# A change to a kernel

A Trainium2 kernel in raw Bass. Each change is traced through the code before it is run; then its result is given, and at the end why.

## The inputs

From the reference program:

~~~python
kernel_name = 'mk_gnn_ffn_d4_gnn_r8_fc1d30'
~~~

The reference program's inputs, by name, type and shape:

~~~text
x: float32 [512, 512]
src: int32 [8704]
dst: int32 [8704]
edge_attr_2: float32 [8704, 2]
edge_weight: float32 [8704]
L0_gnn_Wq: float32 [512, 512]
L0_gnn_bq: float32 [512]
L0_gnn_Wk: float32 [512, 512]
L0_gnn_bk: float32 [512]
L0_gnn_Wv: float32 [512, 512]
L0_gnn_bv: float32 [512]
L0_gnn_Wo: float32 [512, 512]
L0_gnn_bo: float32 [512]
L0_ffn_ln1_g: float32 [512]
L0_ffn_ln1_b: float32 [512]
L0_ffn_Wq: float32 [512, 512]
L0_ffn_bq: float32 [512]
L0_ffn_Wk: float32 [512, 512]
L0_ffn_bk: float32 [512]
L0_ffn_Wv: float32 [512, 512]
L0_ffn_bv: float32 [512]
L0_ffn_Wo: float32 [512, 512]
L0_ffn_bo: float32 [512]
L0_ffn_gate_W: float32 [512, 8]
L0_ffn_gate_b: float32 [8]
L0_ffn_W1: float32 [8, 512, 2048]
L0_ffn_b1: float32 [8, 2048]
L0_ffn_W2: float32 [8, 2048, 512]
L0_ffn_b2: float32 [8, 512]
L1_gnn_Wl: float32 [3, 512, 512]
L1_gnn_bl: float32 [3, 512]
L1_gnn_Wr: float32 [3, 512, 512]
L1_gnn_br: float32 [3, 512]
L1_gnn_We: float32 [3, 2, 512]
L1_gnn_att: float32 [3, 512]
L1_gnn_b_out: float32 [3, 512]
L1_gnn_gamma: float32 [3, 512]
L1_gnn_beta: float32 [3, 512]
L1_ffn_ln_g: float32 [512]
L1_ffn_ln_b: float32 [512]
L1_ffn_attn_w: float32 [512, 512]
L1_ffn_attn_b: float32 [512]
L1_ffn_gate_w: float32 [8, 512]
L1_ffn_fc1_w: float32 [8, 2048, 512]
L1_ffn_fc1_b: float32 [8, 2048]
L1_ffn_fc2_w: float32 [8, 512, 2048]
L1_ffn_fc2_b: float32 [8, 512]
L1_ffn_next_w: float32 [512, 512]
L1_ffn_next_b: float32 [512]
L2_gnn_weight: float32 [512, 512]
L2_gnn_bias: float32 [512]
L2_ffn_gate_w: float32 [512, 16]
L2_ffn_w1: float32 [16, 512, 256]
L2_ffn_b1: float32 [16, 256]
L2_ffn_w2: float32 [16, 256, 512]
L2_ffn_b2: float32 [16, 512]
L2_ffn_sw1: float32 [512, 256]
L2_ffn_sb1: float32 [256]
L2_ffn_sw2: float32 [256, 512]
L2_ffn_sb2: float32 [512]
L3_gnn_gate_W: float32 [512, 4]
L3_gnn_gate_b: float32 [4]
L3_gnn_Wl: float32 [4, 2, 512, 512]
L3_gnn_bl: float32 [4, 2, 512]
L3_gnn_Wr: float32 [4, 2, 512, 512]
L3_ffn_router_w: float32 [8, 512]
L3_ffn_w_gate: float32 [8, 512, 1024]
L3_ffn_w_up: float32 [8, 512, 1024]
L3_ffn_w_down: float32 [8, 1024, 512]
~~~

## The kernel

This version passes the check below. Parts that the changes do not touch are left out, as marked.

~~~python
from contextlib import ExitStack
import concourse.bass as bass
import numpy as np
from concourse import mybir
F32 = mybir.dt.float32
F16 = mybir.dt.float16
BF16 = mybir.dt.bfloat16
I32 = mybir.dt.int32
U32 = mybir.dt.uint32
F32R = mybir.dt.float32r
ALU = mybir.AluOpType
ACT = mybir.ActivationFunctionType
AX = mybir.AxisListType
P = 128
N = 512
D = 512
T = N // P
EDGES = 8704
ET = EDGES // P
EB = ET + T
EA = EB + T
# ... lines 22 to 24 left out
EXPERTS = 8
NEG = -1e30
EPS = 1e-5
FAR = 2.0 ** 50
# ... lines 29 to 36 left out
class Ticker:
    def __init__(self, sem):
        self.sem, self.base = sem, 0
    def at(self, n):
        return self.base + n
# ... lines 42 to 47 left out
    def link(self, ins):
        self.n += 1
        ins.then_inc(self.t.sem, 1)
        self.eng.wait_ge(self.t.sem, self.t.at(self.n) + self.loop)
# ... lines 52 to 57 left out
def bcast(v, n=P):
    return v.rearrange("(a d) -> a d", a=1).to_broadcast([n, v.shape[0]])
def sb(c, k, name, shape, dt=F32, side=None):
    k.uid += 1
    return c.enter_context(k.nc.sbuf_tensor(f"{name}_{k.uid}", shape, dt, side=side))
# ... lines 63 to 71 left out
    for ticker, n in pairs:
# ... lines 73 to 129 left out
        ch = Chain(v, k.dve_step)
# ... lines 131 to 210 left out
def split3(v, ch, parts, value, rest):
    ch.link(v.tensor_copy(parts[0], value))
    ch.link(v.tensor_tensor(rest, value, parts[0], ALU.subtract))
    ch.link(v.tensor_copy(parts[1], rest))
    ch.link(v.tensor_tensor(rest, rest, parts[1], ALU.subtract))
    return v.tensor_copy(parts[2], rest)
# ... lines 217 to 220 left out
class Adjacency:
# ... lines 222 to 229 left out
    def run(self, edges, early):
        k = self.k
        with ExitStack() as c:
            parts = sb(c, k, "parts", [P, ET, 7], BF16)
            rest = sb(c, k, "rest", [P, ET, 2])
            oh_s, oh_d = [[sb(c, k, n, [P, N], BF16) for _ in range(self.AHEAD)] for n in ("oh_s", "oh_d")]
            stats, mv = sb(c, k, "stats", [P, T, 6]), sb(c, k, "mv", [P, T, 2])
# ... lines 237 to 361 left out
def layernorm(k, x, rows, cols, gain=None, relu=False, early=None, gain_loaded=None):
    nc = k.nc
    with ExitStack() as c:
        stats = sb(c, k, "stats", [P, T, 6])
# ... lines 366 to 420 left out
    def __init__(self, k, c, x, rows, cols, gain=None, gain_loaded=None):
        self.k, self.x, self.rows, self.cols, self.gain, self.gain_loaded = k, x, rows, cols, gain, gain_loaded
        self.stats, self.root, self.normed, self.turned, self.cols_v, self.cols_a = signals(
            c, k, "norm_stats", "norm_root", "normed_rows", "norm_turned", "norm_cols_v", "norm_cols_a")
        self.st, self.mv, self.rstd = sb(c, k, "stats", [P, T, 6]), sb(c, k, "mv", [P, T, 2]), sb(c, k, "rstd", [P, T])
    def vector(self, v):
        k, x, rows, mv, rstd, gain = self.k, self.x, self.rows, self.mv, self.rstd, self.gain
        ch = Chain(v, k.dve_step)
# ... lines 429 to 473 left out
def mm_rows(pe, k, bank, cols, w, start=True, stop=True):
# ... lines 475 to 479 left out
def mm_cols(pe, k, bank, w, cols, start=True, stop=True):
# ... lines 481 to 485 left out
def attention(k, w, mask, base, out, more=None, counts=None, edges=None):
# ... lines 487 to 489 left out
    with ExitStack() as c:
        W = [sb(c, k, f"w{j}", [P, T, D]) for j in range(4)]
# ... lines 492 to 494 left out
        E = sb(c, k, "e", [P, 4, 2, N])
# ... lines 496 to 680 left out
class Routing:
    def __init__(self, k, c, cols, gate, bias, width, how, choices):
        self.k, self.cols, self.gate, self.bias, self.width, self.how = k, cols, gate, bias, width, how
# ... lines 684 to 690 left out
        self.at = sb(c, k, "at", [P, T, 8], U32)
# ... lines 692 to 698 left out
    def tensor(self, pe, bank=0):
        k, width = self.k, self.width
        pe.wait_ge(k.gate_loaded.sem, k.gate_loaded.at(32 if self.bias is not None else 16))
# ... lines 702 to 711 left out
        lg, mx, sm, top, at, atf, masks, wt = (self.lg, self.mx, self.sm, self.top, self.at, self.atf, self.masks,
                                               self.wt)
        ch = Chain(v, k.dve_step)
# ... lines 715 to 753 left out
    def scalar(self, a, bank=0):
        k = self.k
        a.wait_ge(k.gate_mm.sem, k.gate_mm.at(1))
        a.activation(self.logits_at[0:self.width, :], k.ps[0:self.width, bank, :], ACT.Copy).then_inc(k.gate_rows.sem, 1)
# ... lines 758 to 765 left out
class RoutedFfn:
    def __init__(self, k, c, r, norm, granules, w, hidden, gated, spread, result, beside=None, spare=None, y=None):
# ... lines 768 to 771 left out
        self.kept = [Ticker(k.c.enter_context(k.nc.semaphore(f"ffn_kept{granules}_{u}"))) for u in range(2)]
# ... lines 773 to 816 left out
    def first_weights(self, sp, g, e):
# ... lines 818 to 821 left out
        for at, ticker in ((0, k.ffn_first[u]), (half, k.ffn_second[u])):
            for q, m in enumerate((w["Wg"], w["Wu"]) if self.gated else (w["W1"],)):
                sp.dma_start(self.W1[u][q][:, :, at:at + half], m[bass.ds(e, 1)].rearrange(
                    "a (k p) n -> p (a k) n", p=P)[:, :, at:at + half]).then_inc(ticker.sem, 16)
# ... lines 826 to 959 left out
    def scalar(self, a):
# ... lines 961 to 964 left out
        def step(g):
# ... lines 966 to 968 left out
            for q in range(quads):
                a.wait_ge(k.ffn_mm.sem, k.ffn_mm.at(quads * g + q + 1))
                if self.gated:
# ... lines 972 to 974 left out
                    if q == quads - 1:
# ... lines 976 to 978 left out
                        a.activation(self.y[u], k.ps[:, 5 + u, :], ACT.Copy).then_inc(k.ffn_y.sem, 1)
# ... lines 980 to 1002 left out
        ch = Chain(v, k.dve_step)
# ... lines 1004 to 1009 left out
        n_e, before = k.ps[:, 2, 0:EXPERTS], k.ones[:, 0:EXPERTS]
# ... lines 1011 to 1032 left out
        ch = Chain(v, k.dve_step)
# ... lines 1034 to 1102 left out
        ch = Chain(v, k.dve_step)
# ... lines 1104 to 1123 left out
    def pool(self, gp):
# ... lines 1125 to 1136 left out
        first = EXPERTS - 1
# ... lines 1138 to 1145 left out
        if self.beside is not None:
            for q in range(self.quads):
                gp.wait_ge(k.ffn_hidden.sem, k.ffn_hidden.at(self.quads * first + q + 1))
# ... lines 1149 to 1151 left out
        last = gp.value_load(self.own_i[0:1, G + 1:G + 2], min_val=first, max_val=G - 1)
# ... lines 1153 to 1155 left out
        self.further(gp, last, first, G - 1, keep, after)
# ... lines 1157 to 1162 left out
    def run(self):
# ... lines 1164 to 1184 left out
        done(*[(t[u], n * halves[u]) for t, n in zip((k.ffn_first, k.ffn_second, k.ffn_third),
                                                      self.counts()) for u in range(2)],
             (self.first_places, 1), *[(x, 1) for x in (self.last_placed, self.last_turned, self.last_cols)],
             (self.last_added, T), (self.summed, 0 if self.out is None else T),
             (k.stored[0], 0 if self.out is None else 16 * T), (k.ffn_tok[0], 16 * (halves[0] - 1)), (k.ffn_tok[1], 16 * halves[1]),
             *[(k.ffn_back[q][t], 16) for q in range(choices) for t in range(T)],
             (k.emptied, 16 * (G - 1)), (k.chosen, 1), (k.ranks, 1), (k.placed_tokens, 1), (k.owned, 1),
             (k.ffn_sent, 16 * T * choices), (k.ffn_turned, G), (k.ffn_cols, G), (k.ffn_mm, quads * G),
             (k.ffn_hidden, quads * G), (k.ffn_out, G), (k.ffn_y, G), (k.ffn_act, quads * G if self.gated else 0))
class Gat:
# ... lines 1195 to 1214 stand in the diff
             "tile_cols", "aggregated")
        self.oht, self.pen = [sb(c, k, n, [P, EA * P], BF16) for n in ("oht", "pen")]
        spare = ahead.spare
        self.eaT = spare[:, 4096:4096 + self.QUADS * P // 2].bitcast(BF16)
        self.we = spare[:, 5312:5312 + 3 * D // 2].bitcast(BF16).rearrange("p (l n) -> p l n", l=3)
        self.pick = sb(c, k, "pick", [P, EA, T])
        self.dst_far = sb(c, k, "dst_far", [P, EA])
# ... lines 1222 to 1228 left out
        self.eac, self.L, self.sdot, self.me = [sb(c, k, n, [P, EA]) for n in ("eac", "L", "sdot", "me")]
# ... lines 1230 to 1234 left out
        room = ahead.room
# ... lines 1236 to 1238 left out
        self.r = [room[:, 4096 + u * D:4096 + (u + 1) * D] for u in range(QUAD)]
        weights = [room[:, 0:3072]] * 2 + [self.oht[:, 0:6144].bitcast(F32)]
        self.os, self.dh, self.dl = [[[w[:, b + u * n // 2:b + (u + 1) * n // 2].bitcast(F16) for u in range(DEEP)]
                                      for w in weights] for b, n in ((0, N), (DEEP * N // 2, P), (DEEP * (N + P) // 2, P))]
        tiles = [room[:, 5120:7168]] * 2 + [self.pen[:, 0:2 * T * N].bitcast(F32)]
        self.A = [[w[:, t * N:(t + 1) * N] for t in range(T)] for w in tiles]
# ... lines 1245 to 1252 stand in the diff
        self.own_f = room[:, 9472:9472 + EA]
        self.w_in, self.w_rest, self.w_br = room[0:72, 9664:9728], room[0:72, 9728:9792], room[0:24, 9888:9952]
        self.w3 = [room[0:72, 9792 + 32 * q:9824 + 32 * q].bitcast(BF16) for q in range(3)]
    def at(self, words, i, width):
        if i < T:
            return width * i
        x, s = words[i // WORD], 2 * (i % WORD) - {P: 0, D: 2}[width]
        return (x >> s if s > 0 else x << -s if s < 0 else x) & (width * (T - 1))
    def words(self, eng, first=0, last=EW):
        return [eng.value_load(self.k.words[0:1, w:w + 1], min_val=0, max_val=P * T ** WORD - 1)
                for w in range(first, last)]
    def layer_in(self, sp, l):
        k = self.k
        for j, m in enumerate(("L1_gnn_Wl", "L1_gnn_Wr")):
            if l:
                done_with = (self.xl_done, self.xr_done)[j]
# ... lines 1269 to 1272 left out
        for dst, m in ((self.bl, k.i["L1_gnn_bl"][l]),
                       (self.b_out, k.i["L1_gnn_b_out"][l]), (self.web[:, 0, :], k.i["L1_gnn_We"][l, 0]),
                       (self.web[:, 1, :], k.i["L1_gnn_We"][l, 1])):
            sp.dma_start(dst, bcast(m)).then_inc(self.vectors.sem, 16)
    def gains_in(self, sp, l):
        k = self.k
        for j, m in enumerate(("L1_gnn_gamma", "L1_gnn_beta")):
            sp.dma_start(self.gain[:, j, :], bcast(k.i[m][l])).then_inc(self.gain_rows.sem, 16)
            if l < self.LAYERS - 1:
                sp.dma_start(self.gain_c[:, j, :], k.i[("gat_gc", "gat_bc")[j]][l]).then_inc(self.gain_cols.sem, 16)
    def sync(self, sp):
        k = self.k
        for to, m in ((self.w_in[0:24, :], "L1_gnn_bl"), (self.w_br, "L1_gnn_br")):
            sp.dma_start(to, k.i[m].rearrange("l (a n) -> (l a) n", n=64)).then_inc(self.we_in.sem, 16)
        sp.dma_start(self.w_in[24:72, :], k.i["L1_gnn_We"].rearrange("l c (a n) -> (l c a) n", n=64)
# ... lines 1288 to 1293 stand in the diff
        sp.wait_ge(self.we_stored.sem, self.we_stored.at(48))
        for g in range(4):
            for j, q in enumerate((0, 1, 0, 2, 0, 1)):
                sp.dma_start(self.we[32 * g + 2 * j:32 * g + 2 * j + 2, :, :],
                             k.we_d[q, 3 * D:9 * D].rearrange("(l c n) -> c l n", l=3, c=2)
                             ).then_inc(self.we_loaded.sem, 16)
            sp.dma_start(self.we[32 * g + 12:32 * g + 15, :, :], k.we_d[:, 0:3 * D].rearrange("q (l n) -> q l n", l=3)
                         ).then_inc(self.we_loaded.sem, 16)
        for l in range(self.LAYERS):
            for t in range(T):
                sp.wait_ge(self.rows_ready.sem, self.rows_ready.at(T * l + t + 1))
                sp.dma_start(k.xl_d[t * P:(t + 1) * P, :], self.XL[:, t, :]).then_inc(self.rows_stored.sem, 16)
# ... lines 1306 to 1311 left out
            if l < self.LAYERS - 1:
                sp.dma_start(self.att, bcast(k.i["L1_gnn_att"][l + 1])).then_inc(self.vectors.sem, 16)
        sp.wait_ge(self.product.sem, self.product.at(EA * self.LAYERS))
        sp.wait_ge(self.linear.sem, self.linear.at(self.QUADS * self.LAYERS))
        self.ahead.first(sp)
    def pool(self, gp):
        k = self.k
        gp.memset(self.eap[:, :, 15:32], 0.0)
        gp.memset(self.eap[:, :, 12:15], 1.0).then_inc(k.pool_step.sem, 1)
        for l in range(self.LAYERS):
# ... lines 1322 to 1327 stand in the diff
                gp.indirect_dma_start(self.G[:, u, :], None, k.xl_d,
                                      bass.IndirectOffsetOnAxis(ap=k.src_i[:, i:i + 1].bitcast(U32), axis=0)
                                      ).then_inc(k.pool_slot[u].sem, 16)
    def landed(self, eng, l, i):
# ... lines 1332 to 1337 left out
    def tensor(self, pe):
        k = self.k
        pe.wait_ge(self.dst_out.sem, self.dst_out.at(1))
        pe.transpose(k.psb[0:EA, 7, 0:P], self.dstb, k.identb[:]).then_inc(self.dst_turned.sem, 1)
# ... lines 1342 to 1349 left out
    def turn_rows(self, pe, l, t):
        k = self.k
        pe.wait_ge(self.normed.sem, self.normed.at(T * l + t + 1))
        if l:
            pe.wait_ge(self.tile_cols.sem, self.tile_cols.at(T * l))
        for f in range(T):
# ... lines 1356 to 1385 stand in the diff
        pe.wait_ge(self.matrix[0].sem, self.matrix[0].at(16 * (l + 1)))
        for t in range(T):
            for f in range(T):
                if t == 0:
                    pe.wait_ge(self.cols.sem, self.cols.at(T * l + f + 1))
# ... lines 1391 to 1404 stand in the diff
                              start=(f == 0), stop=(f == T - 1))
            m.then_inc(self.xr_done.sem, 1)
    def edge_products(self, pe, l):
        k = self.k
        words = self.words(pe)
        pe.wait_ge(self.rows_ready.sem, self.rows_ready.at(T * (l + 1)))
        if l == 0:
            pe.wait_ge(self.we_loaded.sem, self.we_loaded.at(16 * 28))
        for two in range(0, EA, 2):
            for i in (two, two + 1):
# ... lines 1415 to 1422 left out
                pe.matmul(k.ps[:, (i + T) % DEEP, :], self.eaT[32 * g:32 * g + 15, q * P:(q + 1) * P],
# ... lines 1424 to 1492 left out
    def scalar(self, a):
# ... lines 1494 to 1496 left out
        a.wait_ge(self.dst_turned.sem, self.dst_turned.at(1))
        a.activation(self.dstT[0:EA, :], k.psb[0:EA, 7, 0:P], ACT.Copy).then_inc(self.dst_rows.sem, 1)
        for l in range(self.LAYERS):
            if l:
                a.wait_ge(self.gain_cols.sem, self.gain_cols.at(32 * l))
            for f in range(T):
                a.wait_ge(self.turned.sem, self.turned.at(T * l + f + 1))
                if l:
                    m = a.activation(k.NT[:, f, :], k.ps[:, f, :], ACT.Relu, scale=self.gain_c[:, 0, f:f + 1],
                                     bias=self.gain_c[:, 1, f:f + 1])
                else:
                    m = a.activation(k.NT[:, f, :], k.ps[:, f, :], ACT.Copy)
                m.then_inc(self.cols.sem, 1)
            for t in range(T):
# ... lines 1511 to 1527 stand in the diff
            for i in range(EA):
                if i >= DEEP:
                    a.wait_ge(self.added.sem, self.added.at(EA * l + i - DEEP + 1))
                a.activation(self.dh[l][i % DEEP], self.pen[:, i * P:(i + 1) * P], ACT.Relu, scale=-1.0,
                             bias=self.L[:, i:i + 1]).then_inc(self.high.sem, 1)
            a.wait_ge(self.added.sem, self.added.at(EA * (l + 1)))
            for t in range(T):
                a.activation(self.A[l][t], k.ps[:, T + t, :], ACT.Copy, accum_out=self.den[:, t:t + 1]
                             ).then_inc(self.tile_out.sem, 1)
            for t in range(T):
                self.roots(a, l + 1, t)
    def roots(self, a, n, t):
# ... lines 1540 to 1562 stand in the diff
        for t in range(T):
            last = v.bn_stats(self.st[:, t, :], k.X[:, t, :])
        ch.link(last)
        for t in range(T):
            v.bn_aggr(self.mv[:, t, :], self.st[:, t, :]).then_inc(self.stats.sem, 1)
        v.memset(self.XL[:, :, D + 1:ROW], 0.0)
        self.edges.unpack(v, ch)
        v.tensor_copy(self.dstb, k.dst_f[:]).then_inc(self.dst_out.sem, 1)
        for t in range(T):
            self.normalise(v, 0, t, k.X)
        self.tables(v)
        for l in range(self.LAYERS):
            self.biases(v, l)
            self.edge_logits(v, l, self.source_rows(v, l))
            self.edge_weights(v, l)
            self.gather_up(v, l)
        ch.close()
    def normalise(self, v, n, t, rows):
        v.wait_ge(self.root.sem, self.root.at(T * n + t + 1))
        self.ch.link(v.reciprocal(self.rstd[:, t:t + 1], self.rstd[:, t:t + 1]))
        v.tensor_scalar(self.k.N[:, t, :], rows[:, t, :], self.mv[:, t, 0:1], self.rstd[:, t:t + 1],
# ... lines 1584 to 1592 stand in the diff
        v.wait_ge(self.we_in.sem, self.we_in.at(48))
        ch.link(v.tensor_tensor(self.w_in[0:24, :], self.w_in[0:24, :], self.w_br, ALU.add))
        split3(v, ch, self.w3, self.w_in, self.w_rest).then_inc(self.we_split.sem, 1)
        ch.link(v.tensor_copy(self.own_f, k.own[:]))
# ... lines 1597 to 1607 stand in the diff
        for q in range(2):
            last = v.scalar_tensor_tensor(self.xr[:, q, :], self.web[:, q, :], 0.2, self.att, ALU.mult, ALU.mult,
                                          accum_out=self.wc[:, q:q + 1])
        ch.link(last)
        v.tensor_scalar(self.att8, self.att, 0.8, None, ALU.mult)
        v.tensor_tensor(self.b_out, self.b_out, self.bl, ALU.add)
        ch.link(v.tensor_scalar(self.eac[:], k.ea[:, :, 0], self.wc[:, 0:1], None, ALU.mult))
        ch.link(v.memset(self.M[:], -NEG))
        ch.link(v.scalar_tensor_tensor(self.eac[:], k.ea[:, :, 1], self.wc[:, 1:2], self.eac[:], ALU.mult, ALU.add))
    def base(self, v, l, step):
        k, ch = self.k, self.ch
        if step == 0:
            v.wait_ge(self.turned.sem, self.turned.at(T * (l + 1)))
            if l:
                v.wait_ge(self.gain_rows.sem, self.gain_rows.at(32 * l))
# ... lines 1623 to 1633 left out
    def source_rows(self, v, l):
        k, ch = self.k, self.ch
# ... lines 1636 to 1644 left out
        for t in range(T):
            bank, parts = k.ps[:, t, :], [self.XP[:, q, t, :] for q in range(2)]
            v.wait_ge(self.xr_done.sem, self.xr_done.at(T * l + t + 1))
# ... lines 1648 to 1652 left out
    def edge_logits(self, v, l, words):
# ... lines 1654 to 1668 left out
        def logits(i):
            v.wait_ge(self.dotted.sem, self.dotted.at(EA * l + i))
            v.wait_ge(self.linear.sem, self.linear.at(self.QUADS * l + i // QUAD))
            v.tensor_tensor(self.L[:, i - QUAD:i], self.part[:], self.sdot[:, i - QUAD:i], ALU.add
                            ).then_inc(self.logit.sem, 1)
        def lowest(i):
            at = self.at(words, i, P)
            v.wait_ge(self.logit.sem, self.logit.at(self.QUADS * l + i // QUAD + 1))
            if l == 0:
                v.wait_ge(self.pens.sem, self.pens.at(i + 1))
# ... lines 1679 to 1704 left out
    def edge_weights(self, v, l):
        k, ch, h = self.k, self.ch, EA // 2
# ... lines 1707 to 1709 left out
        split3(v, ch, [self.mp[:, :, q] for q in range(3)], self.mc[:], self.mrest[:]).then_inc(self.low_parts.sem, 1)
# ... lines 1711 to 1722 left out
        v.tensor_scalar(self.L[:], self.L[:], 0.0, None, ALU.min).then_inc(self.shifted.sem, 1)
# ... lines 1724 to 1727 left out
        v.tensor_copy(self.L[:], self.hi16[:]).then_inc(self.halves.sem, 1)
        ch.link(v.scalar_tensor_tensor(self.me[:], self.me[:], EX_SCALE, self.hi16[:], ALU.mult, ALU.subtract))
        for i in range(EA):
# ... lines 1731 to 1734 left out
            v.tensor_scalar(self.dl[l][i % DEEP], k.ramp[:, 0:P], k.dst_f[:, i:i + 1], self.me[:, i:i + 1],
                            ALU.is_equal, ALU.mult).then_inc(self.chosen.sem, 1)
    def gather_up(self, v, l):
        k, ch = self.k, self.ch
# ... lines 1739 to 1744 left out
        for t in range(T):
# ... lines 1746 to 1749 left out
            v.bn_aggr(self.mv[:, t, :], self.st[:, t, :]).then_inc(self.stats.sem, 1)
# ... lines 1751 to 1753 left out
    def finish(self, v, l, t):
        k, ch, rows = self.k, self.ch, self.k.N[:, t, :]
# ... lines 1756 to 1758 left out
        if t == 0:
            v.wait_ge(self.gain_rows.sem, self.gain_rows.at(32 * (l + 1)))
        ch.link(v.scalar_tensor_tensor(rows, rows, self.mv[:, t, 0:1], self.gain[:, 0, :], ALU.subtract, ALU.mult))
        v.wait_ge(self.root.sem, self.root.at(T * (l + 1) + t + 1))
        ch.link(v.reciprocal(self.rstd[:, t:t + 1], self.rstd[:, t:t + 1]))
        v.scalar_tensor_tensor(rows, rows, self.rstd[:, t:t + 1], self.gain[:, 1, :], ALU.mult, ALU.add
                               ).then_inc(self.normed.sem, 1)
        v.wait_ge(self.normed.sem, self.normed.at(T * (l + 1) + t + 1))
        ch.link(v.scalar_tensor_tensor(k.X[:, t, :], rows, 0.0, k.X[:, t, :], ALU.max, ALU.add))
        ch.link(v.bn_stats(self.ahead.st[:, t, :], k.X[:, t, :]))
        last = v.bn_aggr(self.ahead.mv[:, t, :], self.ahead.st[:, t, :])
        if t == T - 1:
            ch.link(last)
def gat(k, edges, ahead):
    with ExitStack() as c:
        g = Gat(k, c, c, edges, ahead)
        with k.nc.Block() as block:
# ... lines 1776 to 1785 left out
            def _(a):
                g.scalar(a)
            @block.vector
            def _(v):
# ... lines 1790 to 1796 stand in the diff
                                    g.tile_turned, g.tile_cols, g.aggregated)],
             *[(x, EA * L) for x in (g.product, g.dotted, g.low, g.widened, g.chosen, g.high, g.added)],
             (g.summed, EA // 2 * L))
        done((k.pool_step, 1), (k.counted, 2), (k.ranked, 1), (k.scattered, 16 * ET), (k.sorted, 16),
# ... lines 1801 to 1809 left out
class Positional:
    FF = 2048
    HT = FF // P
    def __init__(self, k, c):
        self.k, self.c = k, c
        self.st, self.mv = [sb(c, k, n, [P, T, m], side="right") for n, m in (("st", 6), ("mv", 2))]
        room = sb(c, k, "w1", [P, 2 * T * self.FF], side="right")
        self.room = room[:]
        self.room_at = k.nc.sbuf_top
        self.W1 = [room[:, u * T * self.FF:(u + 1) * T * self.FF].rearrange("p (f n) -> p f n", f=T) for u in range(2)]
        self.W2 = [sb(c, k, "w2", [P, self.HT, D], side="right")]
        self.spare = self.W2[0][:].rearrange("p s n -> p (s n)")
    def first(self, sp):
        self.load_first(sp, 0)
        self.load_second(sp, 0, experts=(0,))
    def room_second(self):
        self.W2.append(sb(self.c, self.k, "w2", [P, self.HT, D], side="right"))
    def load_first(self, sp, j, q=None):
        k = self.k
        for q in range(T) if q is None else (q,):
            for u in range(2):
                o = slice(q * 512, (q + 1) * 512)
                sp.dma_start(self.W1[u][:, :, o], rows_of(k.i["fc1T"][2 * j + u])[:, :, o]
                             ).then_inc(k.pos_first[u][q].sem, 16)
    def load_second(self, sp, j, q=None, experts=(0, 1)):
        k = self.k
        for q in range(T) if q is None else (q,):
            for u in experts:
                o = slice(q * T, (q + 1) * T)
                sp.dma_start(self.W2[u][:, o, :], rows_of(k.i["fc2T"][2 * j + u])[:, o, :]
                             ).then_inc(k.pos_second[u][q].sem, 16)
def positional_ffn(k, c, x):
# ... lines 1842 to 1847 left out
    with ExitStack() as c:
# ... lines 1849 to 1853 left out
        XA, W = sb(c, k, "xa", [P, T, N]), sb(c, k, "w", [P, T, D])
# ... lines 1855 to 1863 left out
        with k.nc.Block() as block:
            @block.sync
            def _(sp):
# ... lines 1867 to 1877 left out
                for j in range(1, PAIRS):
# ... lines 1879 to 1881 left out
                    if j == PAIRS - 1:
                        sp.wait_ge(biased.sem, biased.at(j))
                        sp.dma_start(nb, bcast(i_["L1_ffn_next_b"])).then_inc(k.loaded.sem, 16)
# ... lines 1885 to 1888 left out
            def _(pe):
                keep_busy(pe, k, 7, 9)
                for g in range(2):
                    for t in range(T):
                        pe.wait_ge(normed.sem, normed.at(T * g + t + 1))
                        for f in range(T):
                            m = pe.transpose(k.ps[:, T * g + f, t * P:(t + 1) * P], rows[g][:, t, f * P:(f + 1) * P],
                                             k.ident[:])
                            if t == T - 1:
                                m.then_inc(turned.sem, 1)
# ... lines 1899 to 1909 left out
                def first(j, q):
# ... lines 1911 to 1972 left out
            def _(a):
                for g in range(2):
                    if g:
                        a.wait_ge(stats.sem, stats.at(1))
                    a.activation(rstd[:, g, :], var[:] if g else x.mv[:, :, 1], ACT.Sqrt, bias=k.eps[:, 0:1]).then_inc(root.sem, 1)
                    if g:
                        a.wait_ge(k.loaded.sem, k.loaded.at(80))
                    for f in range(0, T, 1 + g):
                        a.wait_ge(turned.sem, turned.at(T * g + f + 1))
                        if g == 0:
                            a.activation(k.NT[:, f, :], k.ps[:, f, :], ACT.Copy).then_inc(cols_a.sem, 1)
                        else:
                            a.activation(N2T[:, f, :], k.ps[:, T + f, :], ACT.Identity, bias=gc[:, 1, f:f + 1],
                                         scale=gc[:, 0, f:f + 1]).then_inc(cols_a.sem, 1)
# ... lines 1987 to 1989 left out
                for n in range(T * PAIRS):
# ... lines 1991 to 1994 left out
                    for s in range(T):
                        for u in range(2):
                            m = a.activation(hT[:, T * q + s, u * SL:(u + 1) * SL],
                                             k.ps[:, 4 + q % 2, s * P + u * SL:s * P + (u + 1) * SL], ACT.Gelu,
                                             bias=b1[:, 2 * j + u, T * q + s:T * q + s + 1])
# ... lines 2000 to 2003 left out
            def _(v):
                ch = Chain(v, k.dve_step)
                v.wait_ge(root.sem, root.at(1))
                ch.link(v.reciprocal(rstd[:, 0, :], rstd[:, 0, :]))
                ch.link(v.tensor_tensor(var[:], x.mv[:, :, 1], rstd[:, 0, :], ALU.mult))
                v.tensor_tensor(var[:], var[:], rstd[:, 0, :], ALU.mult).then_inc(stats.sem, 1)
                for g in range(2):
                    if g:
                        v.wait_ge(root.sem, root.at(2))
                        ch.link(v.reciprocal(rstd[:, 1, :], rstd[:, 1, :]))
                        ch.link(v.tensor_tensor(rstd[:, 1, :], rstd[:, 1, :], rstd[:, 0, :], ALU.mult))
                    for t in range(T):
                        v.tensor_scalar(rows[g][:, t, :], k.X[:, t, :], x.mv[:, t, 0:1], rstd[:, g, t:t + 1],
                                        ALU.subtract, ALU.mult).then_inc(normed.sem, 1)
                v.wait_ge(k.loaded.sem, k.loaded.at(80))
                for f in (1, 3):
                    v.wait_ge(turned.sem, turned.at(T + f + 1))
# ... lines 2021 to 2075 left out
def graph_conv(k, beside):
    nc = k.nc
    AHEAD = 12
    with ExitStack() as c:
# ... lines 2080 to 2083 left out
        W, bias = sb(c, k, "w", [P, T, D]), sb(c, k, "bias", [P, D])
        sup, AT = sb(c, k, "sup", [P, T, D]), sb(c, k, "at", [P, T, N])
        rest = sb(c, k, "rest", [P, EB])
# ... lines 2087 to 2094 left out
        with nc.Block() as block:
            @block.sync
            def _(sp):
                sp.dma_start(W[:], rows_of(k.i["L2_gnn_weight"])).then_inc(k.loaded.sem, 16)
                sp.dma_start(bias[:], bcast(k.i["L2_gnn_bias"])).then_inc(k.loaded.sem, 16)
# ... lines 2100 to 2145 left out
            def _(a):
                a.activation(rstd[:], k.row_mv[:, :, 1], ACT.Sqrt, bias=k.eps[:, 0:1]).then_inc(k.conv_root.sem, 1)
# ... lines 2148 to 2157 left out
                for f in (0, 2):
                    a.wait_ge(k.conv_turned.sem, k.conv_turned.at(f + 1))
                    a.activation(k.NT[:, f, :], k.ps[:, f, :], ACT.Copy).then_inc(k.conv_cols_a.sem, 1)
                for i in range(1, EB):
                    weigh(i)
                    if i % 4 == 0 and i // 4 <= T:
                        t = i // 4 - 1
                        a.wait_ge(k.conv_out.sem, k.conv_out.at(t + 1))
                        a.activation(sup[:, t, :], k.ps[:, T + t, :], ACT.Copy).then_inc(k.sup_out.sem, 1)
                a.wait_ge(k.conv_added.sem, k.conv_added.at(EB))
                for f in (0, 2):
                    a.activation(AT[:, f, :], k.ps[:, f, :], ACT.Copy).then_inc(k.at_a.sem, 1)
# ... lines 2170 to 2214 left out
class ExpertChoice:
    E, CAP, FF = 16, 32, 256
    HT, GE = FF // P, P // CAP
    GROUPS = E // GE
    AHEAD = 3
    def __init__(self, k, c):
        E, CAP, FF, HT, GROUPS = self.E, self.CAP, self.FF, self.HT, self.GROUPS
# ... lines 2222 to 2247 left out
def expert_choice_ffn(k, x):
    nc = k.nc
    E, CAP, FF, HT, GE, GROUPS = x.E, x.CAP, x.FF, x.HT, x.GE, x.GROUPS
    with ExitStack() as c:
# ... lines 2252 to 2256 left out
        val, at, at_f = sb(c, k, "val", [E, CAP]), sb(c, k, "at", [E, CAP], U32), sb(c, k, "at_f", [E, CAP])
# ... lines 2258 to 2265 left out
        layernorm(k, k.X, k.N, k.NT, early=lambda sp: x.group(sp, 2))
        with nc.Block() as block:
# ... lines 2268 to 2274 left out
            def _(pe):
# ... lines 2276 to 2280 left out
                def turn(g):
                    pe.wait_ge(k.pool_slot[g].sem, k.pool_slot[g].at(16))
                    if g:
                        pe.wait_ge(k.turned[0].sem, k.turned[0].at(g))
# ... lines 2285 to 2289 left out
                def first(g):
                    u = g % x.AHEAD
                    pe.wait_ge(k.turned[0].sem, k.turned[0].at(g + 1))
# ... lines 2293 to 2302 left out
                def second(g):
                    u = g % x.AHEAD
                    pe.wait_ge(k.exped.sem, k.exped.at(g + 1))
                    if g:
                        pe.wait_ge(k.turned[1].sem, k.turned[1].at(g))
# ... lines 2308 to 2310 left out
                    pe.wait_ge(k.turned[1].sem, k.turned[1].at(g + 1))
# ... lines 2312 to 2409 left out
            def _(a):
# ... lines 2411 to 2416 left out
                for g in range(GROUPS + 1):
                    if g < GROUPS:
# ... lines 2419 to 2421 left out
                        a.activation(tokT[g % 2][:].rearrange("p f n -> p (f n)"), k.ps[:, 4, :], ACT.Copy
                                     ).then_inc(k.turned[0].sem, 1)
                        a.wait_ge(k.maxed.sem, k.maxed.at(g + 1))
                        a.activation(h[g % 2][:], h[g % 2][:], ACT.Gelu_apprx_tanh).then_inc(k.exped.sem, 1)
                    if g:
# ... lines 2427 to 2429 left out
                        a.activation(hT[(g - 1) % 2][:].rearrange("p s n -> p (s n)"), k.ps[:, 7, 0:HT * P],
                                     ACT.Copy).then_inc(k.turned[1].sem, 1)
# ... lines 2432 to 2443 left out
def sage(k):
    nc, i_ = k.nc, k.i
    E = 4
    with ExitStack() as c:
# ... lines 2448 to 2453 left out
        W = [[sb(c, k, "w", [P, T, D]) for _ in range(4)] for _ in range(2)]
# ... lines 2455 to 2471 left out
        with nc.Block() as block:
# ... lines 2473 to 2524 left out
            def _(a):
                norm.scalar(a)
                for t in range(T):
                    a.wait_ge(neighbors.sem, neighbors.at(t + 1))
                    a.activation(A0[:, t, :], k.ps[:, T + t, :], ACT.Copy).then_inc(meant.sem, 1)
# ... lines 2530 to 2569 left out
def program(nc, i, y):
    with ExitStack() as c:
        k = Kernel(nc, i, c)
        (k.loaded, k.mm, k.ready, k.copied, k.maxed, k.exped, k.probs, k.tp, k.av, k.heads, k.out,
         k.dve_step, k.pool_step, k.valued) = [Ticker(c.enter_context(nc.semaphore(n))) for n in (
             "loaded", "mm", "ready", "copied", "maxed", "exped", "probs", "tp", "av", "heads", "out",
             "dve_step", "pool_step", "valued")]
        k.slot = [Ticker(c.enter_context(nc.semaphore(f"slot{j}"))) for j in range(6)]
        k.pool_slot = [Ticker(c.enter_context(nc.semaphore(f"pool_slot{j}"))) for j in range(FAR_AHEAD)]
        k.turned = [Ticker(c.enter_context(nc.semaphore(f"turned{j}"))) for j in range(2)]
        k.counted, k.ranked, k.scattered, k.sorted = [Ticker(c.enter_context(nc.semaphore(n))) for n in (
            "counted", "ranked", "scattered", "sorted")]
        k.pos_first, k.pos_second = [[[Ticker(c.enter_context(nc.semaphore(f"{n}{u}{q}"))) for q in range(T)]
                                      for u in range(2)] for n in ("position_first", "position_second")]
        k.gate_loaded, k.gate_mm, k.gate_rows, k.gate_turned, k.gate_ready, k.gate_exped = [Ticker(c.enter_context(nc.semaphore(n))) for n in (
            "gate_loaded", "gate_mm", "gate_rows", "gate_turned", "gate_ready", "gate_exped")]
        k.gain_loaded = Ticker(c.enter_context(nc.semaphore("gain_loaded")))
        k.hidden_turned, k.ec_shared, k.ec_bias = [Ticker(c.enter_context(nc.semaphore(n))) for n in (
            "hidden_turned", "choice_shared", "choice_bias")]
        k.ec_first, k.ec_second = [[Ticker(c.enter_context(nc.semaphore(f"{n}{j}"))) for j in range(3)]
                                   for n in ("choice_first", "choice_second")]
        k.ffn_first, k.ffn_second, k.ffn_third, k.ffn_tok = [
            [Ticker(c.enter_context(nc.semaphore(f"{n}{u}"))) for u in range(2)] for n in (
                "ffn_first", "ffn_second", "ffn_third", "ffn_tok")]
        k.ffn_back = [[Ticker(c.enter_context(nc.semaphore(f"ffn_back{q}{t}"))) for t in range(T)] for q in range(2)]
        k.emptied, k.ffn_sent = [Ticker(c.enter_context(nc.semaphore(n))) for n in ("emptied", "ffn_sent")]
        k.stored = [Ticker(c.enter_context(nc.semaphore(f"stored{j}"))) for j in range(2)]
        k.ps = c.enter_context(nc.psum_tensor("ps", [P, 8, 512], F32))
        k.psb = k.ps[:].bitcast(BF16)
        k.X, k.N, k.NT, k.Cn = [sb(c, k, n, [P, T, D]) for n in ("X", "N", "NT", "Cn")]
        k.ident, k.ones, k.before = [sb(c, k, n, [P, P]) for n in ("ident", "ones", "before")]
        k.identb, k.onesb, k.beforeb = [sb(c, k, n, [P, P], BF16) for n in ("identb", "onesb", "beforeb")]
        k.zrow, k.ramp_f, k.ramp = sb(c, k, "zrow", [P, N]), sb(c, k, "ramp_f", [P, N]), sb(c, k, "ramp", [P, N], F16)
        k.node_i, k.node_f = sb(c, k, "node_i", [P, T], I32), sb(c, k, "node_f", [P, T])
# ... lines 2604 to 2606 left out
        k.src_f, k.dst_f = sb(c, k, "src_f", [P, EA]), sb(c, k, "dst_f", [P, EA])
        k.ea = sb(c, k, "ea", [P, EA, 2])
        k.inv_deg, k.has_out = sb(c, k, "inv_deg", [P, T]), sb(c, k, "has_out", [P, T])
        k.eps = sb(c, k, "eps", [P, 1])
# ... lines 2611 to 2616 stand in the diff
        k.at_d, k.val_d = nc.dram_tensor("at_d", (N,), I32).ap(), nc.dram_tensor("val_d", (N,), F32).ap()
        spread, result = [nc.dram_tensor(n, (G3 * P, D), F32).ap() for n in ("spread_d", "result_d")]
        cp = c.enter_context(ExitStack())
        with ExitStack() as ce:
            cs = ce.enter_context(ExitStack())
# ... lines 2622 to 2634 left out
            with ExitStack() as c1:
# ... lines 2636 to 2638 left out
                def gains(sp):
                    for x, m in zip(gb, ("L0_ffn_ln1_g", "L0_ffn_ln1_b")):
                        sp.dma_start(x, bcast(i[m])).then_inc(k.gain_loaded.sem, 16)
# ... lines 2642 to 2666 left out
def kernel(**inputs):
# ... lines 2668 to 2672 left out
    def turned(w):
# ... lines 2674 to 2697 left out
~~~

## The check

Each version is built for the chip and then run in the instruction-level simulator with its race detector on. The run must end, and the outputs must be finite and agree with the reference within bounds. A version can fail by a data race, a semaphore race, a deadlock, NaN or inf, wrong values, a read of memory that it has not written, or a refusal by the build. The simulator fills memory that was never written with NaN and refuses most reads of bytes that still belong to an earlier tile.

## Change 1, to the kernel above

~~~diff
--- before.py
+++ after.py
@@ -1195,20 +1195,22 @@
     LAYERS = 3
     QUADS = EA // QUAD
     GROUP = 4 * P
-    JOBS = 3 + QUADS
-    GROUPS = (0, 6, 12, 17, JOBS)
+    JOBS = 3
+    PIECE = EA // 4
+    PENS = 6
     def __init__(self, k, c, c_edges, edges, ahead):
         self.k, self.edges, self.ahead = k, edges, ahead
         nc = k.nc
-        (self.vectors, self.gain_rows, self.gain_cols, self.we_in, self.we_stored, self.we_loaded, self.rows_stored,
+        self.dst_back = [Ticker(k.c.enter_context(nc.semaphore(f"dst_back{q}"))) for q in range(4)]
+        (self.dst_stored, self.vectors, self.gain_rows, self.gain_cols, self.we_in, self.we_stored, self.we_loaded, self.rows_stored,
          *self.matrix) = [Ticker(k.c.enter_context(nc.semaphore(n))) for n in (
-             "gat_vectors", "gain_rows", "gain_cols", "we_in", "we_stored", "we_loaded", "rows_stored", "gat_wl", "gat_wr")]
-        (self.we_split, self.dst_out, self.dst_turned, self.dst_rows, self.ea_parts, self.job, self.job_v, self.job_a,
-         self.squared, self.stats, self.root, self.normed, self.turned, self.cols, self.xl_done, self.xr_done,
+             "dst_stored", "gat_vectors", "gain_rows", "gain_cols", "we_in", "we_stored", "we_loaded", "rows_stored", "gat_wl", "gat_wr")]
+        (self.we_split, self.dst_out, self.dst_turned, self.dst_rows, self.ea_parts, self.job, self.job_a,
+         self.owners, self.stats, self.root, self.normed, self.turned, self.cols, self.xl_done, self.xr_done,
          self.rows_ready, self.xr_parts, self.product, self.summed, self.dotted, self.linear, self.logit,
          self.low, self.widened, self.rows_copied, self.pens, self.low_turned, self.low_parts, self.looked_up, self.shifted, self.exped, self.halves,
          self.chosen, self.high, self.added, self.tile_out, self.tile_turned, self.tile_cols, self.aggregated) = signals(
-             c, k, "we_split", "dst_out", "dst_turned", "dst_rows", "ea_parts", "job", "job_v", "job_a", "squared",
+             c, k, "we_split", "dst_out", "dst_turned", "dst_rows", "ea_parts", "job", "job_a", "owners",
              "stats", "root", "normed", "gat_turned", "gat_cols", "xl_done", "xr_done", "rows_ready", "xr_parts",
              "product", "summed", "dotted", "linear", "logit", "low", "widened", "rows_copied", "pens", "low_turned", "low_parts",
              "looked_up", "shifted", "gat_exped", "halves", "chosen", "high", "added", "tile_out", "tile_turned",
@@ -1245,8 +1247,8 @@
         self.G = room[:, 7168:7168 + FAR_AHEAD * ROW].rearrange("p (u n) -> p u n", u=FAR_AHEAD)
         self.eap = room[:, 7168:7168 + EA * 16].bitcast(BF16).rearrange("p (i c) -> p i c", c=32)
         self.dstb = room[:, 8448:8448 + EA // 2].bitcast(BF16)
-        self.dstT, self.minus = room[:, 4096:4096 + P // 2].bitcast(BF16), room[:, 4160:4161]
-        self.sq = [room[:, 3072 + u * N:3072 + (u + 1) * N] for u in range(2)]
+        self.dstT = room[:, 4096:4096 + P // 2].bitcast(BF16)
+        self.dst_all = room[:, 11520:11520 + EA * P // 2].bitcast(BF16)
         self.p3 = [room[:, 8704 + q * EA:8704 + (q + 1) * EA].bitcast(BF16).rearrange("p (i c) -> p i c", c=2)
                    for q in range(3)]
         self.rest = room[:, 9216:9216 + 2 * EA].rearrange("p (i c) -> p i c", c=2)
@@ -1288,6 +1290,12 @@
                      ).then_inc(self.we_in.sem, 16)
         sp.dma_start(self.att, bcast(k.i["L1_gnn_att"][0])).then_inc(self.vectors.sem, 16)
         self.layer_in(sp, 0)
+        sp.wait_ge(self.dst_rows.sem, self.dst_rows.at(1))
+        sp.dma_start(k.dst_d.rearrange("(i p) -> i p", p=P), self.dstT[0:EA, :]).then_inc(self.dst_stored.sem, 16)
+        sp.wait_ge(self.dst_stored.sem, self.dst_stored.at(16))
+        for q in range(4):
+            o = slice(q * self.PIECE * P, (q + 1) * self.PIECE * P)
+            sp.dma_start(self.dst_all[:, o], bcast(k.dst_d[o])).then_inc(self.dst_back[q].sem, 16)
         sp.wait_ge(self.we_split.sem, self.we_split.at(1))
         for q in range(3):
             sp.dma_start(k.we_d[q].rearrange("(p n) -> p n", n=64), self.w3[q]).then_inc(self.we_stored.sem, 16)
@@ -1322,6 +1330,8 @@
             gp.wait_ge(self.rows_stored.sem, self.rows_stored.at(16 * T * (l + 1)))
             for i in range(T, EA):
                 u = (i - T) % FAR_AHEAD
+                if l == 0 and i == T:
+                    gp.wait_ge(self.owners.sem, self.owners.at(4))
                 if i >= T + FAR_AHEAD:
                     gp.wait_ge(self.product.sem, self.product.at(EA * l + i - FAR_AHEAD + 1))
                     gp.wait_ge(self.linear.sem, self.linear.at(self.QUADS * l + (i - FAR_AHEAD) // QUAD + 1))
@@ -1356,30 +1366,14 @@
             m = pe.transpose(k.ps[:, f, t * P:(t + 1) * P], k.N[:, t, f * P:(f + 1) * P], k.ident[:])
             if t == T - 1:
                 m.then_inc(self.turned.sem, 1)
-    def freed(self, pe, n):
-        if n >= T:
-            ticker, count = self.emptier(n - T)
-            pe.wait_ge(ticker.sem, ticker.at(count))
-    def emptier(self, n):
-        if n < 3:
-            return self.job_a, n + 1
-        q = n - 3
-        return (self.job_a, 4 + q // 2) if q % 2 else (self.job_v, 1 + q // 2)
-    def jobs(self, pe, first, last):
-        k = self.k
-        for n in range(first, last):
-            self.freed(pe, n)
-            if n < 3:
-                pe.wait_ge(self.ea_parts.sem, self.ea_parts.at(1))
-                for j in range(min(8, self.QUADS - 8 * n)):
-                    q = 8 * n + j
-                    m = pe.transpose(k.psb[:, n % T, j * P:(j + 1) * P],
-                                     self.eap[:, 4 * q:4 * q + 4, :].rearrange("p i c -> p (i c)"), k.identb[:])
-            else:
-                for u in range(4):
-                    i = 4 * (n - 3) + u
-                    m = pe.matmul(k.ps[:, n % T, u * P:(u + 1) * P], k.identb[0:EA, i:i + 1].to_broadcast([EA, P]),
-                                  self.dstT[0:EA, :], start=True, stop=True)
+    def jobs(self, pe):
+        k = self.k
+        pe.wait_ge(self.ea_parts.sem, self.ea_parts.at(1))
+        for n in range(self.JOBS):
+            for j in range(min(8, self.QUADS - 8 * n)):
+                q = 8 * n + j
+                m = pe.transpose(k.psb[:, n, j * P:(j + 1) * P],
+                                 self.eap[:, 4 * q:4 * q + 4, :].rearrange("p i c -> p (i c)"), k.identb[:])
             m.then_inc(self.job.sem, 1)
     def rows(self, pe, l):
         k = self.k
@@ -1391,14 +1385,11 @@
                 m = pe.matmul(k.ps[:, T + t, :], k.NT[:, f, t * P:(t + 1) * P], self.W[0][:, f, :],
                               start=(f == 0), stop=(f == T - 1))
             m.then_inc(self.xl_done.sem, 1)
-            if l == 0:
-                if t == 0:
-                    pe.wait_ge(self.dst_rows.sem, self.dst_rows.at(1))
-                self.jobs(pe, self.GROUPS[t], self.GROUPS[t + 1])
+            if l == 0 and t == 0:
+                self.jobs(pe)
         pe.wait_ge(self.matrix[1].sem, self.matrix[1].at(16 * (l + 1)))
         if l == 0:
-            pe.wait_ge(self.job_v.sem, self.job_v.at((self.QUADS + 1) // 2))
-            pe.wait_ge(self.job_a.sem, self.job_a.at(3 + self.QUADS // 2))
+            pe.wait_ge(self.job_a.sem, self.job_a.at(self.JOBS))
         for t in range(T):
             for f in range(T):
                 m = pe.matmul(k.ps[:, t, :], k.NT[:, f, t * P:(t + 1) * P], self.W[1][:, f, :],
@@ -1511,17 +1502,21 @@
                 a.wait_ge(self.xl_done.sem, self.xl_done.at(T * l + t + 1))
                 a.activation(self.XL[:, t, 0:D], k.ps[:, T + t, :], ACT.Copy).then_inc(self.rows_copied.sem, 1)
                 if l == 0:
-                    self.empty_jobs(a, self.GROUPS[t], self.GROUPS[t + 1])
+                    if t == 0:
+                        self.empty_jobs(a)
+                    if t < T - 1:
+                        self.penalties(a, t * self.PENS, (t + 1) * self.PENS)
             if l:
                 a.wait_ge(self.aggregated.sem, self.aggregated.at(T * l))
             for i in range(EA):
                 if i >= DEEP:
                     a.wait_ge(self.product.sem, self.product.at(EA * l + i - DEEP + 1))
+                if l == 0 and i % self.PIECE == 0:
+                    a.wait_ge(self.owners.sem, self.owners.at(i // self.PIECE + 1))
                 a.activation(self.wide[:, i % DEEP, :], self.oht[:, i * P:(i + 1) * P], ACT.Copy
                              ).then_inc(self.widened.sem, 1)
-                if l == 0:
-                    a.activation(self.pen[:, i * P:(i + 1) * P], k.ramp[:, 0:P], ACT.Square, scale=FAR,
-                                 bias=self.dst_far[:, i:i + 1]).then_inc(self.pens.sem, 1)
+                if l == 0 and i >= (T - 1) * self.PENS:
+                    self.penalties(a, i, i + 1)
             a.wait_ge(self.shifted.sem, self.shifted.at(l + 1))
             a.activation(self.me[:], self.L[:], ACT.Exp).then_inc(self.exped.sem, 1)
             a.wait_ge(self.halves.sem, self.halves.at(l + 1))
@@ -1540,23 +1535,16 @@
         a.wait_ge(self.stats.sem, self.stats.at(T * n + t + 1))
         a.activation(self.rstd[:, t:t + 1], self.mv[:, t, 1:2], ACT.Sqrt, bias=self.k.eps[:, 0:1]
                      ).then_inc(self.root.sem, 1)
-    def empty_jobs(self, a, first, last):
-        k = self.k
-        for n in range(first, last):
-            if self.emptier(n)[0] is not self.job_a:
-                continue
+    def penalties(self, a, first, last):
+        for i in range(first, last):
+            a.activation(self.pen[:, i * P:(i + 1) * P], self.k.ramp[:, 0:P], ACT.Square, scale=FAR,
+                         bias=self.dst_far[:, i:i + 1]).then_inc(self.pens.sem, 1)
+    def empty_jobs(self, a):
+        k = self.k
+        for n in range(self.JOBS):
             a.wait_ge(self.job.sem, self.job.at(n + 1))
-            if n < 3:
-                w = min(8, self.QUADS - 8 * n) * P
-                a.activation(self.eaT[:, n * 8 * P:n * 8 * P + w], k.psb[:, n % T, 0:w], ACT.Copy
-                             ).then_inc(self.job_a.sem, 1)
-            else:
-                q = n - 3
-                sq = self.sq[q // 2 % 2]
-                a.activation(sq, k.ps[:, n % T, :], ACT.Square, bias=self.minus).then_inc(self.squared.sem, 1)
-                a.wait_ge(self.squared.sem, self.squared.at(q // 2 + 1))
-                a.activation(self.oht[:, q * self.GROUP:(q + 1) * self.GROUP], sq, ACT.Relu, scale=-1.0,
-                             bias=k.ones[:, 0:1]).then_inc(self.job_a.sem, 1)
+            w = min(8, self.QUADS - 8 * n) * P
+            a.activation(self.eaT[:, n * 8 * P:n * 8 * P + w], k.psb[:, n, 0:w], ACT.Copy).then_inc(self.job_a.sem, 1)
     def vector(self, v):
         k = self.k
         self.ch = ch = Chain(v, k.dve_step)
@@ -1584,9 +1572,8 @@
                         ALU.subtract, ALU.mult).then_inc(self.normed.sem, 1)
     def tables(self, v):
         k, ch = self.k, self.ch
-        split3(v, ch, self.p3, k.ea[:], self.rest)
+        ch.link(split3(v, ch, self.p3, k.ea[:], self.rest))
         v.wait_ge(k.pool_step.sem, k.pool_step.at(1))
-        ch.link(v.tensor_scalar(self.minus, k.node_f[:, 0:1], -1.0, None, ALU.mult))
         for j, q in enumerate((0, 0, 1, 0, 2, 1)):
             last = v.tensor_copy(self.eap[:, :, 2 * j:2 * j + 2], self.p3[q])
         last.then_inc(self.ea_parts.sem, 1)
@@ -1597,11 +1584,11 @@
         v.tensor_scalar(self.dst_far[:], k.dst_f[:], -FAR, None, ALU.mult)
         for b in range(T):
             v.tensor_scalar(self.pick[:, :, b], self.own_f, float(b), None, ALU.is_equal)
-        for q in range(0, self.QUADS, 2):
-            n = q + 3
-            v.wait_ge(self.job.sem, self.job.at(n + 1))
-            v.tensor_scalar(self.oht[:, q * self.GROUP:(q + 1) * self.GROUP], k.ps[:, n % T, :], k.node_f[:, 0:1],
-                            None, ALU.is_equal).then_inc(self.job_v.sem, 1)
+        for q in range(4):
+            o = slice(q * self.PIECE * P, (q + 1) * self.PIECE * P)
+            v.wait_ge(self.dst_back[q].sem, self.dst_back[q].at(16))
+            v.tensor_scalar(self.oht[:, o], self.dst_all[:, o], k.node_f[:, 0:1], None, ALU.is_equal
+                            ).then_inc(self.owners.sem, 1)
     def biases(self, v, l):
         k, ch = self.k, self.ch
         v.wait_ge(self.vectors.sem, self.vectors.at(80 * (l + 1)))
@@ -1790,7 +1777,7 @@
                 g.vector(v)
         L, Q = g.LAYERS, g.QUADS
         done((g.we_split, 1), (g.dst_out, 1), (g.dst_turned, 1), (g.dst_rows, 1), (g.ea_parts, 1), (g.job, g.JOBS),
-             (g.job_a, 12), (g.job_v, 10), (g.squared, 9), (g.stats, T * (L + 1)), (g.root, T * (L + 1)),
+             (g.job_a, g.JOBS), (g.owners, 4), (g.stats, T * (L + 1)), (g.root, T * (L + 1)),
              (g.normed, T * (L + 1)), (g.low_turned, L), (g.low_parts, L), (g.looked_up, 2 * L), (g.shifted, L),
              (g.exped, L), (g.halves, L), (g.linear, Q * L), (g.logit, Q * L), (g.pens, EA),
              *[(x, T * L) for x in (g.turned, g.rows_copied, g.cols, g.xl_done, g.xr_done, g.rows_ready, g.xr_parts, g.tile_out,
@@ -2611,6 +2598,7 @@
         k.row_st, k.row_mv = sb(c, k, "row_st", [P, T, 6]), sb(c, k, "row_mv", [P, T, 2])
         G0, G3 = (N + EXPERTS * (P - 1)) // P, (2 * N + EXPERTS * (P - 1)) // P
         k.xl_d = nc.dram_tensor("xl_d", (N, ROW), F32).ap()
+        k.dst_d = nc.dram_tensor("dst_d", (EA * P,), BF16).ap()
         k.we_d = nc.dram_tensor("we_d", (3, 9 * D), BF16).ap()
         k.edges_d = nc.dram_tensor("edges_d", (EB * P, WORDS), F32).ap()
         k.rows_d = nc.dram_tensor("rows_d", (N, D), F32).ap()
~~~

### Trace

1. Hunks in order.
- Constants: JOBS 22 to 3, PIECE = 76 // 4 = 19, PENS = 6. Tickers: `dst_back` ×4 and `dst_stored` added, `job_v` and `squared` dropped, `owners` added.
- Room: `minus` and `sq` go; `dst_all` = room words 11520 up to 16384.
- `sync`: `dstT` goes to DRAM `dst_d`, and four broadcast pieces return to `dst_all`.
- `pool`: waits `owners` at 4 before its first gather.
- `freed` and `emptier` go; `jobs` becomes three transposing jobs into banks 0 to 2. `rows`: all jobs at t == 0, the `dst_rows` and `job_v` waits go, `job_a` target becomes 3.
- `scalar`: `empty_jobs` at t == 0, `penalties` for tiles 0..17 in the t loop and the rest in the i loop, `owners` waits before the widening.
- `tables`: split3 linked, `minus` gone, `oht` made from `dst_all` in four pieces.
- `done`: new counts. `program`: `dst_d`, 9728 BF16.

2. Sizes. EDGES = 8704 gives ET = 68, EB = 72, EA = 76, QUADS = 19. `room` is `w1` of 2 × 4 × 2048 = 16384 words. `dst_all` needs 9728 BF16 = 4864 words, and 11520 + 4864 = 16384: an exact fit. Pieces are 19 × 128 = 2432 columns, and four make 9728.

3. Does the DRAM route give the same table? `dstT[i, p]` goes to `dst_d[i*128 + p]`, so the broadcast gives `dst_all[node, i*128 + p]`. The old matmul selected row i with an identity column and put it at columns i*128 of `oht`. Layouts agree. Values were BF16 before too. The comparison with `k.node_f[:, 0:1]` replaces both the `is_equal` from PSUM and the Relu(1 − square). The DMAs copy BF16 to BF16, so HWDGE makes no cast. SP waits `dst_stored` at 16 before the read back, the completion wait the Trainium skill's DMA page requires. Each returning piece has its own semaphore. Closed.

4. Can SP and DVE block each other? SP issues the three `we_in` DMAs before waiting for `dst_rows`. `dst_rows` needs DVE's `dst_out`, PE's transpose and ACT's copy, all ahead of `tables`. DVE then needs `we_in` at 48, already issued, and increments `we_split`. Its `dst_back` waits come after that, while SP issues those DMAs before waiting for `we_split`. No cycle.

5. Bank 7 after the removed PE wait on `dst_rows`. ACT reads `k.psb[0:EA, 7, 0:P]`; PE writes `k.ps[:, T + t, :]`, bank 7, at t = 3. At t == 0 PE waits for `cols` from f = 0 to 3. Those increments come from ACT instructions behind the `dstT` copy, and the PSUM page states ScalarE is strict FIFO. The order is kept by `pe.wait_ge(self.cols.sem, ...)`.

6. Banks 0 to 2 for the jobs. The prior contents are transposed rows copied by ACT, covered by the same `cols` waits. Jobs hold 8, 8 and 3 transposes, using at most 8 × 128 BF16 = 2 KiB, one bank. ACT empties each at `job` 1, 2, 3, and PE waits `job_a` at 3 before writing W[1] products to banks 0 to 3. `done` carries 3 for each. Closed.

7. Overlays. `dstT` shares words with `r[0]`, now read by a DMA. SP's `dst_stored` wait precedes the `dst_back` DMAs, DVE waits for all four, and its `owners` increments order later users. The gathers into `G`, whose end depends on unprinted ROW and FAR_AHEAD, wait for `owners` at 4, after every DVE read of `dst_all`. `ahead.first(sp)` waits for all products, which need those gathers. Earlier users of words 11520 and up are in omitted lines.

8. `owners` on ACT: i = 0, 19, 38, 57 wait for 1, 2, 3, 4. DVE produces these without needing ACT's widening. `oht` pieces match those tile bounds. Closed.

9. `pens` order. t = 0 gives tiles 0..5, t = 1 gives 6..11, t = 2 gives 12..17; the i loop gives 18..75. The total is 76 in ascending order, so DVE's `pens.at(i + 1)` still names the right tile.

10. What does `penalties` read, and who wrote it? It reads `k.ramp`, an old constant, and `bias=self.dst_far[:, i:i + 1]`. The printed writer of `dst_far` is DVE in `tables`: `v.tensor_scalar(self.dst_far[:], k.dst_f[:], -FAR, None, ALU.mult)`. DVE's sequence there is split3 of `k.ea`, wait `pool_step`, six copies with `ea_parts` on the last, wait `we_in` at 48, add, split3 with `we_split`, `own_f`, then `dst_far`, `pick`, and the four `owners`.

11. ACT's path to the first penalty, l = 0, t = 0: `xl_done` at 1, copy to `XL`, `job` at 1, 2, 3, three copies, then penalty 0. `xl_done` needs W[0] and `cols`, reaching back through `turned` to `normed`, before `tables`. `job` needs `ea_parts` at 1, which fires five linked steps plus several instructions before the `dst_far` write. So none of these waits covers it.

12. Could another wait cover it? At t = 1 and 2 ACT adds only `xl_done` at 2 and 3, which depend on PE matmuls. The first ACT wait on something DVE signals after `dst_far` is `owners` at 1, in the i loop, after penalties 0..17. That hunk is contiguous from `xl_done` onward, so no omitted line lies between.

13. Was it ordered before? The old penalties ran in the i loop after all jobs. Old job 7 waited in `freed` for `emptier(3)` = `job_v` at 1, which DVE incremented after `dst_far`; ACT waited for later jobs. Removing `job_v` and hoisting the penalties severs that chain.

14. What happens in time? After `ea_parts`, PE makes 19 transposes and ACT three copies, while DVE runs short operations once `we_in` has landed. `dst_far` may well be written first and the numbers come out right. A late `we_in` DMA would instead let ACT read unwritten bytes. Either way, nothing orders the write and the read.

15. The link around split3 of `k.ea` replaces the removed `minus` link, so the `p3` reads stay ordered and the chain count is unchanged.

16. Ranking. The unordered DVE write and ACT read of `dst_far` exists on every schedule, first at penalty 0. An unwritten read is possible only if DVE is late, and wrong values follow only from that. The DRAM round trip and the overlays traced hold. The forecast is a data race on `dst_far` between Vector and Scalar in layer 0.

Verdict before the run: it fails with a data race (chance of passing: 6 in 100).

### Result

The version failed with a data race.

~~~text
RaceCondition: Single-core race (core 0)
READ(dst_far_193) without proper synchronization with prior op WRITE(dst_far_193) which is DVE instruction #670, but this READ is only synchronized with DVE instructions through #662.
Prior Instruction I-16069 : DVE TensorScalarPtr wait:S[dve_step]>=137 out=[dt.float32@dst_far_193_set:[[76, 128], [1, 76]]] in=[dt.float32@dst_f_22_set:[[76, 128], [1, 76]], -1125899906842624] op0=AluOpType.mult reverse0=False op1=AluOpType.bypass reverse1=False apply_transpose=False is_tensor_scalar_addr=False is_scalar_tensor_tensor=False is_tensor_tensor_scan=False negate_second_output=False 
Current Instruction I-14967 : ACT Activation out=[dt.bfloat16@pen_191_set:[[9728, 128], [1, 128]]] in=[dt.float16@ramp_13_set:[[512, 128], [1, 128]], dt.float32@dst_far_193_set:[[76, 128], [1, 1]], 1125899906842624, 0] func=ActivationFunctionType.Square  update:S[pens_176]++1
~~~

## Trying a fix

Steps 10 and 11 found it: DVE #670 is the `dst_far` write, the ACT read I-14967 a hoisted penalty. #662 fits the last `eap` copy, which carries `ea_parts`. Writing `dst_far` ahead of it repairs the order and keeps the hoist; waiting for `owners` would delay it.

~~~diff
--- before.py
+++ after.py
@@ -1573,4 +1573,5 @@
     def tables(self, v):
         k, ch = self.k, self.ch
+        v.tensor_scalar(self.dst_far[:], k.dst_f[:], -FAR, None, ALU.mult)
         ch.link(split3(v, ch, self.p3, k.ea[:], self.rest))
         v.wait_ge(k.pool_step.sem, k.pool_step.at(1))
@@ -1582,5 +1583,4 @@
         split3(v, ch, self.w3, self.w_in, self.w_rest).then_inc(self.we_split.sem, 1)
         ch.link(v.tensor_copy(self.own_f, k.own[:]))
-        v.tensor_scalar(self.dst_far[:], k.dst_f[:], -FAR, None, ALU.mult)
         for b in range(T):
             v.tensor_scalar(self.pick[:, :, b], self.own_f, float(b), None, ALU.is_equal)
~~~

The write now precedes DVE's `ea_parts` increment, PE waits for that before the jobs, and ACT waits for `job` before penalty 0. `dst_f` was already read by the `dstb` copy, so its input is ready. No count or space changes. The remaining risk is a second race that the first one hid, likely in the overlays of `dst_all` or `dstT`, whose earlier users are left out; a pass is still the likelier end. Chance of passing: 85 in 100.

The patched version passed the check.

The run confirms that the race on `dst_far` is gone and that no second fault shows in the simulator; the patched version was not run on a chip. The patch cures the fault: it adds no semaphore or wait, and the early penalties stay. Its price is that one more DVE instruction stands ahead of `ea_parts`. The overlay risk named in the forecast rested on left-out lines.

## Why change 1 failed

The rule, from the Trainium skill's architecture page, is that engines run independently and are ordered only by semaphores; unsynchronized access to the same memory is a real hazard. In the passing kernel the penalties followed all jobs, and the `job_v` wait in `freed` carried the order to ACT.

A run of change 1 on a chip could therefore go wrong: a late `we_in` DMA could hold DVE back, and ACT could read `dst_far` before it is written. That was not run.

The trace in hindsight. The forecast was right, by the right cause. Steps 10 to 12 decided it, and step 13 names the lost protection correctly.

One count is false. Step 11 says `ea_parts` "fires five linked steps plus several instructions before the `dst_far` write". There are six linked steps (the add, four in `split3`, `own_f`) and one unlinked, the last copy of `split3`.

Step 7 left earlier users of words 11520 and up, and the end of `G`, to left-out lines. The patched version keeps `dst_all` there and passes, so the simulator met no fault from either; where `G` ends stays unprinted. The trace named no second fault, and the run showed none.

To carry over. When a change moves an instruction ahead of waits or deletes a semaphore chain, list every operand of each instruction it affects, bias and output included. For each earlier conflicting access by another engine, check that some remaining order, such as a wait or a chain of waits, reaches an increment that comes with or after the completion of that access.
